# A change to a kernel

A Trainium2 kernel in raw Bass. Each change is traced through the code before it is run; then its result is given, and at the end why.

## The inputs

From the reference program:

~~~python
kernel_name = 'mk_xattn_seq_d1_seqx_r4_661fa9'
~~~

The reference program's inputs, by name, type and shape:

~~~text
x: float32 [32, 256, 256]
ctx_768: float32 [32, 256, 192]
L0_xattn_Wq1: float32 [256, 1024]
L0_xattn_Wk1: float32 [256, 1024]
L0_xattn_Wv1: float32 [256, 1024]
L0_xattn_Wo1: float32 [1024, 256]
L0_xattn_bo1: float32 [256]
L0_xattn_Wq2: float32 [256, 1024]
L0_xattn_Wk2: float32 [192, 1024]
L0_xattn_Wv2: float32 [192, 1024]
L0_xattn_Wo2: float32 [1024, 256]
L0_xattn_bo2: float32 [256]
L0_xattn_Wp: float32 [256, 2048]
L0_xattn_bp: float32 [2048]
L0_xattn_W2: float32 [1024, 256]
L0_xattn_b2: float32 [256]
L0_xattn_g1: float32 [256]
L0_xattn_be1: float32 [256]
L0_xattn_g2: float32 [256]
L0_xattn_be2: float32 [256]
L0_xattn_g3: float32 [256]
L0_xattn_be3: float32 [256]
~~~

## The kernel

This version passes the check below. Parts that the changes do not touch are left out, as marked.

~~~python
from contextlib import ExitStack
import concourse.bass as bass
from concourse import mybir
F32 = mybir.dt.float32
F32R = mybir.dt.float32r
ALU = mybir.AluOpType
ACT = mybir.ActivationFunctionType
AX_X = mybir.AxisListType.X
P = 128
DIM = 256
KT = DIM // P
SEQ = 256
TT = SEQ // P
HEADS = 16
DHEAD = 64
INNER = HEADS * DHEAD
PAIRS = HEADS // 2
CTX = 192
FF = 4 * DIM
EPS = 1e-5
SCALE = DHEAD ** -0.5
HEAD_ROWS = (slice(0, DHEAD), slice(DHEAD, P))
RING = 4
SCORES, EXPS, NORMED, TURNED, LOADED, WEIGHTED, PROJECTED = 1, 2, 3, 4, 6, 6, 8
QUAD = 32
QUADS = P // QUAD
TURN = 2 * TT * TT * QUAD
TURN_CONTEXT, TURN_H = 2, 4
V_COLS = INNER // 4
FIRST, LOOP, LAST, DRAIN = range(4)
def counts(c):
    return not isinstance(c, int) or c > 0
def sequences(nc, eng, n, step):
    for p in range(0, PAIRS, 2):
        step(0, p, FIRST)
    with nc.Fori(1, n - 1, engines=[eng.engine], hint_back_edge=True) as b:
        for p in range(0, PAIRS, 2):
            step(b, p, LOOP)
    for p in range(0, PAIRS, 2):
        step(n - 1, p, LAST)
    for p in range(0, PROJECTED, 2):
        step(n, p, DRAIN)
def alive(part, p, lag):
    return p >= lag if part == FIRST else p < lag if part == DRAIN else True
def make_identity(nc, pool, ident, made):
    pool.memset(ident[:], 0.0).then_inc(made, 1)
    pool.wait_ge(made, 1)
    pool.affine_select(out=ident[:], in_=ident[:], compare_op=ALU.not_equal, fill=1.0, base=0,
                       pattern=[[-1, P]], channel_multiplier=1).then_inc(made, 1)
WEIGHTS = ("wq", "wk", "wv", "wo")
W_COLS = KT * INNER
class AttentionWeights:
    def __init__(self, buffer, loaded, sources, prefetched):
        self.buffer, self.loaded, self.prefetched = buffer, loaded, prefetched
        self.sources = dict(zip(WEIGHTS, sources))
    def raw(self, w):
        i = WEIGHTS.index(w)
        return self.buffer[:, i * W_COLS:(i + 1) * W_COLS]
    def count(self, w):
        return 48 if self.sources[w].shape[0] == CTX else 16
# ... lines 61 to 75 left out
    def load(self, sp):
        sp.dma_start(self.raw_wp, self.wp.rearrange("(k p) n -> p k n", p=P)).then_inc(self.loaded["wp"], 16)
        sp.dma_start(self.raw_w2, self.w2.rearrange("(k p) n -> p k n", p=P)).then_inc(self.loaded["w2"], 16)
def attention(nc, tag, x_in, ctx_in, x_out, weights, bo, gamma, beta, prefetch, yout, y_stored, before):
    n = x_in.shape[0]
    cross = ctx_in is not None
    with ExitStack() as es:
        def sb(name, shape, dt):
            return es.enter_context(nc.sbuf_tensor(tag + name, shape, dt))
        def bank(name, banks=1):
            return es.enter_context(nc.psum_tensor(tag + name, [P, banks * 512], F32))
        def sem(name):
            return es.enter_context(nc.semaphore(tag + name))
# ... lines 89 to 113 left out
            c_t = sb("c_t", [P, KT, SEQ], F32)
            c_hi = sb("c_hi", [P, KT, SEQ], F32R)
# ... lines 116 to 122 left out
        turns = nc.dram_tensor(tag + "turns", [PAIRS, QUADS, QUAD, QUADS, TURN], F32).ap()
# ... lines 124 to 132 left out
        ps_misc = bank("ps_misc")
# ... lines 134 to 154 left out
        c_transposed = sem("c_transposed")
        c_t_ready = sem("c_t_ready")
        c_hi_ready = sem("c_hi_ready")
        c_ready = sem("c_ready")
# ... lines 159 to 162 left out
        v_ready = sem("v_ready")
# ... lines 164 to 169 left out
        turn_stored = [sem("turn_stored0"), sem("turn_stored1")]
        turn_loaded = [sem(f"turn_loaded{i}") for i in range(RING)]
        pv_done = sem("pv_done")
        o_hi_ready = sem("o_hi_ready")
        o_ready = sem("o_ready")
        wo_done = sem("wo_done")
        y_added = sem("y_added")
        def rows(seq):
            return seq.rearrange("(t p) d -> p t d", p=P)
        def stored_count(b, q):
            return 16 * QUADS * (PAIRS // 2 * b + q // 2 + 1)
        block = es.enter_context(nc.Block())
        @block.sync
        def _(sp):
            def load_context(b):
                c = rows(ctx_in[b])
                sp.dma_start(ct[:, :, 0:CTX], c).then_inc(ctx_loaded, 16)
                sp.dma_start(ct[:, :, CTX:DIM], c[:, :, P:CTX]).then_inc(ctx_loaded, 16)
            sp.dma_start(xt[:], rows(x_in[0])).then_inc(x_loaded, 16)
            if cross:
                load_context(0)
            if not weights.prefetched:
                weights.load(sp)
            def load_next(b):
                sp.wait_ge(xnorm_ready, b)
                sp.dma_start(xt[:], rows(x_in[b])).then_inc(x_loaded, 16)
                if cross:
                    sp.wait_ge(c_transposed, b)
                    load_context(b)
            def load_residual(b):
                sp.dma_start(xres[:], rows(x_in[b])).then_inc(residual_loaded, 16)
            def store(b):
                sp.wait_ge(y_added, b + 1)
                sp.dma_start(rows(x_out[b]), yout[:]).then_inc(y_stored, 16)
            def store_turn(b, p):
                s = PAIRS * b + p - TURNED
                slot = (p - TURNED) % PAIRS
                sp.wait_ge(turned, s + 1)
                for i in range(QUADS):
                    sp.dma_start(turns[slot, :, :, i].rearrange("j k n -> k j n"),
                                 blocks[QUAD * i:QUAD * (i + 1), slot % 2].rearrange("k (j n) -> k j n", j=QUADS)
                                 ).then_inc(turn_stored[slot % 2], 16)
            def load_turn(b, p):
                slot = (p - LOADED) % PAIRS
                sp.wait_ge(turn_stored[slot % 2], stored_count(b, p - LOADED))
                sp.dma_start(probs_t[:, slot % RING], turns[slot].rearrange("j k i n -> (j k) (i n)")
                             ).then_inc(turn_loaded[slot % RING], 16)
            def step(b, p, part):
                for pair in (p, p + 1):
                    if alive(part, pair, LOADED):
                        load_turn(b, pair)
                if part in (FIRST, LOOP) and p == 0:
                    load_next(b + 1)
                for pair in (p, p + 1):
                    if alive(part, pair, TURNED):
                        store_turn(b, pair)
                if part == FIRST and p == 2:
                    prefetch(sp)
                if part in (LOOP, LAST) and p == 6:
                    store(b - 1)
                    sp.wait_ge(y_stored, 16 * b)
                    load_residual(b)
            load_residual(0)
            if before is not None:
                sp.wait_ge(before, 16 * n)
            sequences(nc, sp, n, step)
            store(n - 1)
        @block.gpsimd
        def _(pool):
# ... lines 239 to 242 left out
            def norm_power(b):
                pool.wait_ge(meanvar_ready, TT * (b + 1))
                if counts(c := b):
                    pool.wait_ge(xnorm_ready, c)
                pool.tensor_tensor(var_eps[:], meanvar[:, :, 1], eps[:], ALU.add).then_inc(var_ready, 1)
                pool.wait_ge(var_ready, b + 1)
                pool.tensor_tensor(rstd[:], var_eps[:], minus_half[:], ALU.pow).then_inc(rstd_ready, 1)
            def norm_apply(b):
                pool.wait_ge(rstd_ready, b + 1)
                if counts(c := b):
                    pool.wait_ge(h_transposed, c)
                mean = meanvar[:, :, 0:1].to_broadcast([P, TT, DIM])
                pool.tensor_tensor(xnorm[:], xt[:], mean, ALU.subtract).then_inc(centred, 1)
                pool.wait_ge(centred, b + 1)
                pool.tensor_tensor(xnorm[:], xnorm[:], rstd[:].unsqueeze(2).to_broadcast([P, TT, DIM]),
                                   ALU.mult).then_inc(xnorm_ready, 1)
            def low_h(b):
                pool.wait_ge(h_hi_ready, b + 1)
                pool.tensor_tensor(h_lo[:], h_t[:], h_hi[:].bitcast(F32), ALU.subtract).then_inc(h_ready, 1)
            def low_context(b):
                pool.wait_ge(c_hi_ready, b + 1)
                pool.wait_ge(h_ready, b + 1)
                pool.tensor_tensor(c_lo[:], c_t[:, 0], c_hi[:, 0].bitcast(F32), ALU.subtract).then_inc(c_ready, 1)
            def residual(b):
                pool.wait_ge(residual_loaded, 16 * (b + 1))
                bias = bo_row[:].unsqueeze(1).to_broadcast([P, TT, DIM])
                pool.tensor_tensor(xres[:], xres[:], bias, ALU.add).then_inc(xres_ready, 1)
            def normalise(b, p):
                s = PAIRS * b + p - NORMED
                slot = (p - NORMED) % RING
                pool.wait_ge(inv_ready, s + 1)
                scale = row_inv[:, slot].unsqueeze(2).to_broadcast([P, 2 * TT, SEQ])
                tile = probs[:, slot % 2].rearrange("p h t k -> p (h t) k")
                pool.tensor_tensor(tile, tile, scale, ALU.mult).then_inc(probs_ready, 1)
            def step(b, p, part):
                for pair in (p, p + 1):
                    if alive(part, pair, NORMED):
                        normalise(b, pair)
                if part != FIRST and p == 0:
                    residual(b - 1)
                if part in (FIRST, LOOP) and p == 2:
                    norm_power(b + 1)
                    norm_apply(b + 1)
                if part in (FIRST, LOOP) and p == 6:
                    low_h(b + 1)
                    if cross:
                        low_context(b + 1)
            norm_power(0)
            norm_apply(0)
            low_h(0)
            if cross:
                low_context(0)
            pool.wait_ge(h_ready, 1)
            pool.wait_ge(w_hi_ready, 4)
            pool.tensor_tensor(w_lo["wo"][:], weights.raw("wo"), w_hi["wo"][:].bitcast(F32),
                               ALU.subtract).then_inc(wo_ready, 1)
            pool.wait_ge(consts_loaded, 48)
            sequences(nc, pool, n, step)
        @block.scalar
        def _(act):
# ... lines 303 to 306 left out
            def weight_high(w):
                act.wait_ge(weights.loaded[w], weights.count(w))
                act.activation(w_hi[w][:], weights.raw(w), ACT.Copy,
                               scale=SCALE if w == "wq" else 1.0).then_inc(w_hi_ready, 1)
            def exps(s, slot, h):
                act.wait_ge(neg_max_ready, 2 * s + h + 1)
                if counts(c := s - 1):
                    act.wait_ge(turned, c)
                for t in range(TT):
                    i = TT * h + t
                    last = act.activation(probs[:, slot % 2, h, t], scores[:, slot % 2, h, t], ACT.Exp,
                                          bias=neg_max[:, slot % 2, i:i + 1],
                                          accum_out=row_sum[:, slot, i:i + 1])
                last.then_inc(exps_done, 1)
            def scale_shift(b):
                act.wait_ge(h_transposed, b + 1)
                if counts(c := b):
                    act.wait_ge(h_ready, c)
                for k in range(KT):
                    last = act.activation(h_t[:, k], ps_misc[:, k * SEQ:(k + 1) * SEQ], ACT.Identity,
                                          bias=beta_c[:, k:k + 1], scale=gamma_c[:, k:k + 1])
                last.then_inc(h_t_ready, 1)
            def high_h(b):
                act.wait_ge(h_t_ready, b + 1)
                if counts(c := PAIRS * b):
                    act.wait_ge(qk_done, c)
                if counts(c := PAIRS // 2 * b):
                    act.wait_ge(v_done, c)
                act.activation(h_hi[:], h_t[:], ACT.Copy).then_inc(h_hi_ready, 1)
            def high_context(b):
                act.wait_ge(c_t_ready, b + 1)
                if counts(c := PAIRS * b):
                    act.wait_ge(qk_done, c)
                if counts(c := PAIRS // 2 * b):
                    act.wait_ge(v_done, c)
                act.activation(c_hi[:], c_t[:], ACT.Copy).then_inc(c_hi_ready, 1)
            def copy_v(b, p):
                quarter = p // 2
                act.wait_ge(v_done, PAIRS // 2 * b + quarter + 1)
                if counts(c := PAIRS * (b - 1) + p + 2):
                    act.wait_ge(pv_done, c)
                act.activation(v[:, :, quarter * V_COLS:(quarter + 1) * V_COLS],
                               ps_misc[:].rearrange("p (t n) -> p t n", n=V_COLS), ACT.Copy).then_inc(v_ready, 1)
            def high_o(b, p):
                act.wait_ge(pv_done, PAIRS * b + p - PROJECTED + 2)
                act.activation(o_hi[:].rearrange("p s q -> p (s q)"), ps_o[:], ACT.Copy).then_inc(o_hi_ready, 1)
            def high_parts(g, p):
                act.wait_ge(qk_done, g + 1)
                if counts(c := g - 1):
                    act.wait_ge(scores_done, c)
                act.activation(qk_hi[:, p % 2], ps_qk[:], ACT.Copy).then_inc(qk_hi_ready, 1)
            def step(b, p, part):
                g = PAIRS * b + p
                if alive(part, p, PROJECTED):
                    high_o(b, p)
                if part != DRAIN:
                    high_parts(g, p)
                if alive(part, p, EXPS):
                    for h in range(2):
                        exps(g - EXPS, (p - EXPS) % RING, h)
                if part != DRAIN:
                    copy_v(b, p)
                    if part in (FIRST, LOOP) and p == TURN_H:
                        scale_shift(b + 1)
                    if part in (FIRST, LOOP) and p == 6:
                        high_h(b + 1)
                        if cross:
                            high_context(b + 1)
                    high_parts(g + 1, p + 1)
                if alive(part, p + 1, EXPS):
                    for h in range(2):
                        exps(g + 1 - EXPS, (p + 1 - EXPS) % RING, h)
            weight_high("wq")
            weight_high("wk")
            act.wait_ge(consts_loaded, 48)
            scale_shift(0)
            high_h(0)
            if cross:
                high_context(0)
            weight_high("wv")
            weight_high("wo")
            sequences(nc, act, n, step)
        @block.vector
        def _(dve):
            def norm_stats(b):
                dve.wait_ge(x_loaded, 16 * (b + 1))
                for t in range(TT):
                    nc.vector.bn_stats(stats[:, t], xt[:, t]).then_inc(stats_ready, 1)
                dve.wait_ge(stats_ready, TT * (b + 1))
                nc.vector.memset(pause[:], 0.0)
                for t in range(TT):
                    nc.vector.bn_aggr(meanvar[:, t], stats[:, t]).then_inc(meanvar_ready, 1)
            def context_copy(b):
                dve.wait_ge(c_transposed, b + 1)
                nc.vector.tensor_copy(c_t[:].rearrange("p k q -> p (k q)"), ps_misc[:]).then_inc(c_t_ready, 1)
            def output(b):
                dve.wait_ge(wo_done, PAIRS * (b + 1))
                dve.wait_ge(xres_ready, b + 1)
                nc.vector.tensor_tensor(yout[:].rearrange("p t d -> p (t d)"), ps_y[:],
                                        xres[:].rearrange("p t d -> p (t d)"), ALU.add).then_inc(y_added, 1)
            def low_context(b):
                dve.wait_ge(c_hi_ready, b + 1)
                nc.vector.tensor_tensor(c_hi[64:P, 1], c_t[64:P, 1], c_hi[64:P, 1].bitcast(F32),
                                        ALU.subtract).then_inc(c_ready, 1)
            def maxima(s, slot, h):
                r = slice(TT * h, TT * h + TT)
                dve.wait_ge(scores_done, s + 1)
                nc.vector.tensor_reduce(neg_max[:, slot, r], scores[:, slot, h], AX_X, ALU.max,
                                        negate=True).then_inc(neg_max_ready, 1)
            def low_parts(g, p):
                slot = p % 2
                dve.wait_ge(qk_hi_ready, g + 1)
                if counts(c := g - 1):
                    dve.wait_ge(scores_done, c)
                nc.vector.tensor_tensor(qk_lo[:, slot], ps_qk[:], qk_hi[:, slot].bitcast(F32),
                                        ALU.subtract).then_inc(qk_ready, 1)
            def turn(b, p):
                s = PAIRS * b + p - TURNED
                slot = (p - TURNED) % 2
                dve.wait_ge(probs_ready, s + 1)
                if counts(c := stored_count(b, p - TURNED - 2)):
                    dve.wait_ge(turn_stored[slot], c)
                nc.vector.transpose(blocks[:, slot].rearrange("p (j a q) -> p a j q", j=QUADS, q=QUAD),
                                    probs[:, slot].rearrange("p h t (k j q) -> p (h t k) j q", j=QUADS, q=QUAD)
                                    ).then_inc(turned, 1)
            def inverse(b, p):
                s = PAIRS * b + p - NORMED
                slot = (p - NORMED) % RING
                dve.wait_ge(exps_done, 2 * s + 2)
                nc.vector.reciprocal(row_inv[:, slot], row_sum[:, slot]).then_inc(inv_ready, 1)
            def low_o(b, p):
                dve.wait_ge(o_hi_ready, PAIRS // 2 * b + (p - PROJECTED) // 2 + 1)
                nc.vector.tensor_tensor(o_lo[:].rearrange("p s q -> p (s q)"), ps_o[:],
                                        o_hi[:].rearrange("p s q -> p (s q)").bitcast(F32),
                                        ALU.subtract).then_inc(o_ready, 1)
            def step(b, p, part):
                g = PAIRS * b + p
                if alive(part, p, NORMED):
                    inverse(b, p)
                if alive(part, p, PROJECTED):
                    low_o(b, p)
                if alive(part, p, TURNED):
                    turn(b, p)
                if part != DRAIN:
                    low_parts(g, p)
                if part != FIRST and p == 6:
                    output(b - 1)
                if alive(part, p + 1, TURNED):
                    turn(b, p + 1)
                if alive(part, p + 1, NORMED):
                    inverse(b, p + 1)
                if part in (FIRST, LOOP) and p == 2:
                    norm_stats(b + 1)
                if alive(part, p, SCORES):
                    maxima(g - SCORES, (p - SCORES) % 2, 0)
                if part != DRAIN:
                    low_parts(g + 1, p + 1)
                if part in (FIRST, LOOP) and p == TURN_CONTEXT and cross:
                    context_copy(b + 1)
                if alive(part, p, SCORES):
                    maxima(g - SCORES, (p - SCORES) % 2, 1)
                if part in (FIRST, LOOP) and p == 6 and cross:
                    low_context(b + 1)
                if alive(part, p + 1, SCORES):
                    for h in range(2):
                        maxima(g + 1 - SCORES, (p + 1 - SCORES) % 2, h)
            norm_stats(0)
            if cross:
                context_copy(0)
            for i, w in enumerate(("wq", "wk", "wv")):
                if w == "wv" and cross:
                    low_context(0)
                dve.wait_ge(w_hi_ready, i + 1)
                if w == "wq":
                    nc.vector.scalar_tensor_tensor(w_lo[w][:], weights.raw(w), SCALE, w_hi[w][:].bitcast(F32),
                                                   ALU.mult, ALU.subtract).then_inc(w_ready, 1)
                else:
                    nc.vector.tensor_tensor(w_lo[w][:], weights.raw(w), w_hi[w][:].bitcast(F32),
                                            ALU.subtract).then_inc(w_ready, 1)
            sequences(nc, dve, n, step)
        @block.tensor
        def _(pe):
# ... lines 489 to 509 left out
            def project_v(b, p, part):
                quarter = p // 2
                if counts(c := PAIRS // 2 * b + quarter):
                    pe.wait_ge(v_ready, c)
                if cross and part in (FIRST, LOOP) and p == TURN_CONTEXT + 2:
                    pe.wait_ge(c_t_ready, b + 2)
                if part in (FIRST, LOOP) and p == TURN_H + 2:
                    pe.wait_ge(h_t_ready, b + 2)
                if part == FIRST and p == 0:
                    pe.wait_ge(w_ready, 3)
                passes = list(terms(not cross, "wv"))
                for t in range(TT):
                    for j, (a, m) in enumerate(passes):
                        last = nc.tensor.matmul(ps_misc[:, t * V_COLS:(t + 1) * V_COLS], a[:, t * P:(t + 1) * P],
                                                m[:, quarter * V_COLS:(quarter + 1) * V_COLS],
                                                start=j == 0, stop=j == len(passes) - 1)
                last.then_inc(v_done, 1)
# ... lines 527 to 532 left out
            def transpose_h(b):
                pe.wait_ge(xnorm_ready, b + 1)
                if counts(c := PAIRS // 2 * b - 1):
                    pe.wait_ge(v_ready, c)
                if cross:
                    pe.wait_ge(c_t_ready, b + 1)
                transposes(xnorm, h_transposed)
            def transpose_context(b):
                pe.wait_ge(ctx_loaded, 32 * (b + 1))
                if counts(c := PAIRS // 2 * b - 2):
                    pe.wait_ge(v_ready, c)
                transposes(ct, c_transposed)
            def project_qk(b, p):
                pe.wait_ge(h_hi_ready, b + 1)
                if counts(c := PAIRS * b + p):
                    pe.wait_ge(qk_ready, c)
                project_pair(ps_qk[:, 0:SEQ], p, True, "wq", b + 1 if p == 0 else None)
                if cross:
                    pe.wait_ge(c_ready, 2 * (b + 1))
                project_pair(ps_qk[:, SEQ:2 * SEQ], p, not cross, "wk").then_inc(qk_done, 1)
            def score(b, p):
                s = PAIRS * b + p - SCORES
                slot = (p - SCORES) % 2
                pe.wait_ge(qk_ready, s + 1)
                if counts(c := 2 * (s - 1)):
                    pe.wait_ge(exps_done, c)
                passes = ((qk_hi, qk_hi), (qk_lo, qk_hi), (qk_hi, qk_lo))
                for i, (q, k) in enumerate(passes):
                    for t in range(TT):
                        for h in range(2):
                            rows = HEAD_ROWS[h]
                            last = nc.tensor.matmul(scores[:, slot, h, t], q[rows, slot, t * P:(t + 1) * P],
                                                    k[rows, slot, SEQ:2 * SEQ], start=i == 0 and t == 0,
                                                    stop=i == len(passes) - 1 and t == TT - 1,
                                                    skip_group_check=True)
                last.then_inc(scores_done, 1)
            def weigh(b, p):
                q = (p - WEIGHTED) % PAIRS
                seq = b if p >= WEIGHTED else b - 1
                pe.wait_ge(v_ready, PAIRS // 2 * seq + q // 2 + 1)
                if counts(c := PAIRS // 2 * b + (p - WEIGHTED) // 2):
                    pe.wait_ge(o_ready, c)
                slot = (p - WEIGHTED) % RING
                pe.wait_ge(turn_loaded[slot], 16 * (PAIRS // RING * b + (p - WEIGHTED) // RING + 1))
                turned_t = probs_t[:, slot].rearrange("p (i h t k q) -> p h k t i q", h=2, t=TT, k=TT, q=QUAD)
                half = q % 2
                for k in range(TT):
                    for h in range(2):
                        c = (2 * q + h) * DHEAD
                        last = nc.tensor.matmul(
                            ps_o[DHEAD * h:DHEAD * (h + 1), half * SEQ:(half + 1) * SEQ],
                            v[:, k, c:c + DHEAD], turned_t[:, h, k], start=k == 0 and half == 0,
                            stop=k == TT - 1 and half == 1, skip_group_check=True)
                last.then_inc(pv_done, 1)
            def project_out(b, p):
                q = p % PAIRS
                if q == 0:
                    pe.wait_ge(wo_ready, 1)
                pe.wait_ge(o_ready, PAIRS // 2 * b + (p - PROJECTED) // 2 + 1)
                for t in range(TT):
                    for i, (a, m) in enumerate(((o_hi, wo_hi), (o_lo, wo_hi), (o_hi, wo_lo))):
                        last = nc.tensor.matmul(ps_y[:, t * DIM:(t + 1) * DIM], a[:, q % 2, t * P:(t + 1) * P],
                                                m[:, q], start=q == 0 and t == 0 and i == 0,
                                                stop=q == PAIRS - 1 and t == TT - 1 and i == 2,
                                                skip_group_check=True)
                last.then_inc(wo_done, 1)
            def step(b, p, part):
                if part != DRAIN:
                    project_qk(b, p)
                    project_v(b, p, part)
                for pair in (p, p + 1):
                    if alive(part, pair, PROJECTED):
                        project_out(b, pair)
                if part != DRAIN:
                    project_qk(b, p + 1)
                if part in (FIRST, LOOP) and p == TURN_CONTEXT and cross:
                    transpose_context(b + 1)
                if part in (FIRST, LOOP) and p == TURN_H:
                    transpose_h(b + 1)
                for pair in (p, p + 1):
                    if alive(part, pair, SCORES):
                        score(b, pair)
                for pair in (p, p + 1):
                    if alive(part, pair, WEIGHTED):
                        weigh(b, pair)
            pe.wait_ge(ident_made, 2)
            if cross:
                transpose_context(0)
            transpose_h(0)
            pe.wait_ge(w_ready, 2)
            sequences(nc, pe, n, step)
GROUP = 2
GT = GROUP * TT
GTOK = GROUP * SEQ
HT = FF // P
WP_PARTS = (slice(FF, FF + 512), slice(0, 512), slice(FF + 512, 2 * FF), slice(512, FF))
DOWN = 2
def feed_forward(nc, tag, x_in, x_out, weights, bp, b2, gamma, beta, before):
    n = x_in.shape[0] // GROUP
    with ExitStack() as es:
        def sb(name, shape, dt):
            return es.enter_context(nc.sbuf_tensor(tag + name, shape, dt))
        def bank(name, banks=1):
            return es.enter_context(nc.psum_tensor(tag + name, [P, banks * 512], F32))
        def sem(name):
            return es.enter_context(nc.semaphore(tag + name))
# ... lines 639 to 674 left out
        y_stored = sem("y_stored")
# ... lines 676 to 695 left out
        def rows(group):
            return group.rearrange("(t p) d -> p t d", p=P)
        def groups(eng, step):
            for j in range(HT):
                step(0, 0, j, FIRST)
# ... lines 701 to 711 left out
        def _(sp):
            def load(b, parity):
# ... lines 714 to 716 left out
                sp.dma_start(xt[:, parity], rows(x_in[b])).then_inc(x_loaded[parity], 16)
            def store(b):
                sp.wait_ge(y_added, 2 * (b + 1))
                sp.dma_start(rows(x_out[b]), yout[:]).then_inc(y_stored, 16)
            load(0, 0)
            sp.wait_ge(before, 16 * GROUP * n)
# ... lines 723 to 731 left out
            for b in range(n - 3, n):
                store(b)
            sp.wait_ge(y_stored, 16 * n)
        @block.gpsimd
        def _(pool):
# ... lines 737 to 739 left out
            def norm_power(b):
                pool.wait_ge(var_ready, b + 1)
                if counts(c := b):
                    pool.wait_ge(xnorm_ready, c)
                pool.tensor_tensor(rstd[:], var_eps[:], minus_half[:], ALU.pow).then_inc(rstd_ready, 1)
            def residual(b, parity):
                pool.wait_ge(x_loaded[parity], 8 * (b - parity) + 16)
                if counts(c := 2 * b):
                    pool.wait_ge(y_added, c)
                if counts(c := 16 * b):
                    pool.wait_ge(y_stored, c)
                bias = b2_row[:].unsqueeze(1).to_broadcast([P, GT, DIM])
                pool.tensor_tensor(xres[:], xt[:, parity], bias, ALU.add).then_inc(xres_ready, 1)
# ... lines 753 to 762 left out
        def _(act):
# ... lines 764 to 769 left out
            for cols in WP_PARTS:
                act.activation(wp_hi[:, :, cols], weights.raw_wp[:, :, cols], ACT.Copy).then_inc(w_hi_ready, 1)
            act.wait_ge(weights.loaded["w2"], 16)
            act.activation(w2_hi[:], weights.raw_w2, ACT.Copy).then_inc(w_hi_ready, 1)
            act.wait_ge(consts_loaded, 64)
            def step(b, parity, j, part):
                if part == DRAIN:
                    return
                i = HT * b + j
                slot = j % 2
                act.wait_ge(gate_done, i + 1)
                if counts(c := i - 1):
                    act.wait_ge(gated_ready, c)
                act.activation(gelu[:, slot], ps_gate[slot][:], ACT.Gelu,
                               bias=bp_c[:, HT + j:HT + j + 1]).then_inc(gelu_ready, 1)
                act.wait_ge(gated_ready, i + 1)
                if counts(c := i - 1):
                    act.wait_ge(down_done, c)
                act.activation(u_hi[:, slot], gated[:, slot], ACT.Copy).then_inc(u_hi_ready, 1)
            groups(act, step)
        @block.vector
        def _(dve):
            def norm_stats(b, parity):
                dve.wait_ge(x_loaded[parity], 8 * (b - parity) + 16)
                for t in range(GT):
                    nc.vector.bn_stats(stats[:, t], xt[:, parity, t]).then_inc(stats_ready, 1)
                dve.wait_ge(stats_ready, GT * (b + 1))
                nc.vector.memset(pause[:], 0.0)
                for t in range(GT):
                    nc.vector.bn_aggr(meanvar[:, t], stats[:, t]).then_inc(meanvar_ready, 1)
                dve.wait_ge(meanvar_ready, GT * (b + 1))
                nc.vector.tensor_scalar(var_eps[:], meanvar[:, :, 1], EPS, None, ALU.add).then_inc(var_ready, 1)
            def norm_apply(b, parity):
                dve.wait_ge(rstd_ready, b + 1)
                if counts(c := b):
                    dve.wait_ge(h_transposed, c)
                for t in range(GT):
                    last = nc.vector.tensor_scalar(xnorm[:, t], xt[:, parity, t], meanvar[:, t, 0:1], rstd[:, t:t + 1],
                                                   ALU.subtract, ALU.mult)
                last.then_inc(xnorm_ready, 1)
            def scale_shift(b):
                dve.wait_ge(h_transposed, b + 1)
                for k in range(KT):
                    last = nc.vector.tensor_scalar(h_t[:, k], ps_ht[:, k * GTOK:(k + 1) * GTOK], gamma_c[:, k:k + 1],
                                                   beta_c[:, k:k + 1], ALU.mult, ALU.add)
                last.then_inc(h_t_ready, 1)
            def split_h(b, parity):
                dve.wait_ge(h_t_ready, b + 1)
                if counts(c := HT * (b - 1)):
                    dve.wait_ge(a_done, c)
                nc.vector.tensor_copy(h_hi[:, parity], h_t[:]).then_inc(h_hi_ready, 1)
                dve.wait_ge(h_hi_ready, b + 1)
                nc.vector.tensor_tensor(h_lo[:, parity], h_t[:], h_hi[:, parity].bitcast(F32),
                                        ALU.subtract).then_inc(h_ready, 1)
            norm_stats(0, 0)
            norm_apply(0, 0)
            for i, cols in enumerate(WP_PARTS):
# ... lines 827 to 831 left out
                nc.vector.tensor_tensor(wp_lo[:, :, cols], weights.raw_wp[:, :, cols], wp_hi[:, :, cols].bitcast(F32),
                                        ALU.subtract).then_inc(w_ready, 1)
            dve.wait_ge(w_hi_ready, len(WP_PARTS) + 1)
            nc.vector.tensor_tensor(w2_lo[:], weights.raw_w2, w2_hi[:].bitcast(F32), ALU.subtract).then_inc(w_ready, 1)
            def step(b, parity, j, part):
                i = HT * b + j
                slot = j % 2
                if part != DRAIN:
                    dve.wait_ge(a_done, i + 1)
                    dve.wait_ge(gelu_ready, i + 1)
                    if counts(c := i - 1):
                        dve.wait_ge(u_ready, c)
                    nc.vector.scalar_tensor_tensor(gated[:, slot], ps_a[slot][:], bp_c[:, j:j + 1], gelu[:, slot],
                                                   ALU.add, ALU.mult).then_inc(gated_ready, 1)
                if j == DOWN - 1 and part != FIRST:
                    dve.wait_ge(down_done, HT * b)
                    dve.wait_ge(xres_ready, b)
                    for half in range(2):
                        r = slice(half * TT, (half + 1) * TT)
                        nc.vector.tensor_tensor(yout[:, r].rearrange("p t d -> p (t d)"),
                                                ps_y[:, half * 512:(half + 1) * 512],
                                                xres[:, r].rearrange("p t d -> p (t d)"),
                                                ALU.add).then_inc(y_added, 1)
                if part != DRAIN:
                    dve.wait_ge(u_hi_ready, i + 1)
                    if counts(c := i - 1):
                        dve.wait_ge(down_done, c)
                    nc.vector.tensor_tensor(u_lo[:, slot], gated[:, slot], u_hi[:, slot].bitcast(F32),
                                            ALU.subtract).then_inc(u_ready, 1)
                if part in (FIRST, LOOP):
                    if j == 2:
                        norm_stats(b + 1, 1 - parity)
                    if j == 3:
                        norm_apply(b + 1, 1 - parity)
                    if j == 5:
                        scale_shift(b + 1)
                    if j == 6:
                        split_h(b + 1, 1 - parity)
            groups(dve, step)
        @block.tensor
        def _(pe):
            def transpose_h(b):
                pe.wait_ge(xnorm_ready, b + 1)
                if counts(c := b):
                    pe.wait_ge(h_t_ready, c)
                for k in range(KT):
                    for t in range(GT):
                        last = nc.tensor.transpose(ps_ht[:, k * GTOK + t * P:k * GTOK + (t + 1) * P],
                                                   xnorm[:, t, k * P:(k + 1) * P], ident[:])
                last.then_inc(h_transposed, 1)
            def up(out, column, parity, done):
# ... lines 883 to 885 left out
                last.then_inc(done, 1)
            def step(b, parity, j, part):
                i = HT * b + j
                slot = j % 2
                if part != DRAIN:
                    pe.wait_ge(h_ready, b + 1)
                    if part == FIRST and j % 4 == 0:
                        pe.wait_ge(w_ready, 2 * (j // 4 + 1))
                    if counts(c := i - 1):
                        pe.wait_ge(gelu_ready, c)
                    up(ps_gate[slot][:], FF + j * P, parity, gate_done)
                    if counts(c := i - 1):
                        pe.wait_ge(gated_ready, c)
                    up(ps_a[slot][:], j * P, parity, a_done)
                if alive(part, j, DOWN):
                    q = (j - DOWN) % HT
                    pe.wait_ge(u_ready, i - DOWN + 1)
                    if part == FIRST and q == 0:
                        pe.wait_ge(w_ready, len(WP_PARTS) + 1)
                    if q == 0:
                        if counts(c := 2 * b):
                            pe.wait_ge(y_added, c)
                    for t in range(GT):
                        for s, (a, m) in enumerate(((u_hi, w2_hi), (u_lo, w2_hi), (u_hi, w2_lo))):
                            last = nc.tensor.matmul(ps_y[:, t * DIM:(t + 1) * DIM], a[:, q % 2, t * P:(t + 1) * P],
                                                    m[:, q], start=q == 0 and t % 2 == 0 and s == 0,
                                                    stop=q == HT - 1 and t % 2 == 1 and s == 2,
                                                    skip_group_check=True)
                    last.then_inc(down_done, 1)
                if part in (FIRST, LOOP) and j == 4:
                    transpose_h(b + 1)
# ... lines 917 to 919 left out
_W = "L0_xattn_"
_INS = ["x", "ctx_768"] + [_W + w for w in (
    "Wq1", "Wk1", "Wv1", "Wo1", "bo1", "Wq2", "Wk2", "Wv2", "Wo2", "bo2", "Wp", "bp", "W2", "b2",
    "g1", "be1", "g2", "be2", "g3", "be3")]
def block_program(nc, a, out):
    x1 = nc.dram_tensor("after_self_attention", a["x"].shape, F32).ap()
    x2 = nc.dram_tensor("after_cross_attention", a["x"].shape, F32).ap()
    w = {k[len(_W):]: v for k, v in a.items() if k.startswith(_W)}
    with ExitStack() as es:
        raw = [es.enter_context(nc.sbuf_tensor(f"raw{i}", [P, len(WEIGHTS) * W_COLS], F32)) for i in range(2)]
        def loaded(tag, names):
            return {k: es.enter_context(nc.semaphore(f"{tag}loaded_{k}")) for k in names}
# ... lines 932 to 934 left out
        yout = [es.enter_context(nc.sbuf_tensor(f"yout{i}", [P, TT, DIM], F32)) for i in range(2)]
        stored = [es.enter_context(nc.semaphore(tag + "y_stored")) for tag in ("self_", "cross_")]
# ... lines 937 to 941 left out
def kernel(**inputs):
# ... lines 943 to 947 left out
    for name in _INS:
        arrays["in_" + name] = np.ascontiguousarray(inputs[name])
        aps[name] = nc.dram_tensor("in_" + name, arrays["in_" + name].shape, F32, kind="ExternalInput").ap()
    out = nc.dram_tensor("out", arrays["in_x"].shape, F32, kind="ExternalOutput").ap()
# ... lines 952 to 955 left out
~~~

## The check

Each version is built for the chip and then run in the instruction-level simulator with its race detector on. The run must end, and the outputs must be finite and agree with the reference within bounds. A version can fail by a data race, a semaphore race, a deadlock, NaN or inf, wrong values, a read of memory that it has not written, or a refusal by the build. The simulator fills memory that was never written with NaN and refuses most reads of bytes that still belong to an earlier tile.

## Change 1, to the kernel above

~~~diff
--- before.py
+++ after.py
@@ -21,7 +21,7 @@
 SCALE = DHEAD ** -0.5
 HEAD_ROWS = (slice(0, DHEAD), slice(DHEAD, P))
 RING = 4
-SCORES, EXPS, NORMED, TURNED, LOADED, WEIGHTED, PROJECTED = 1, 2, 3, 4, 6, 6, 8
+SCORES, EXPS, NORMED, TURNED_EVEN, TURNED_ODD, LOADED, WEIGHTED, PROJECTED, SUMMED = 2, 2, 2, 2, 4, 6, 8, 8, 16
 QUAD = 32
 QUADS = P // QUAD
 TURN = 2 * TT * TT * QUAD
@@ -31,15 +31,17 @@
 def counts(c):
     return not isinstance(c, int) or c > 0
 def sequences(nc, eng, n, step):
-    for p in range(0, PAIRS, 2):
-        step(0, p, FIRST)
-    with nc.Fori(1, n - 1, engines=[eng.engine], hint_back_edge=True) as b:
+    for b in range(2):
+        for p in range(0, PAIRS, 2):
+            step(b, p, FIRST)
+    with nc.Fori(2, n - 1, engines=[eng.engine], hint_back_edge=True) as b:
         for p in range(0, PAIRS, 2):
             step(b, p, LOOP)
     for p in range(0, PAIRS, 2):
         step(n - 1, p, LAST)
     for p in range(0, PROJECTED, 2):
         step(n, p, DRAIN)
+    step(n + 1, 0, DRAIN)
 def alive(part, p, lag):
     return p >= lag if part == FIRST else p < lag if part == DRAIN else True
 def make_identity(nc, pool, ident, made):
@@ -176,6 +178,10 @@
         y_added = sem("y_added")
         def rows(seq):
             return seq.rearrange("(t p) d -> p t d", p=P)
+        def live(part, b, p, lag):
+            if part == FIRST:
+                return PAIRS * b + p >= lag
+            return PAIRS * (b - n) + p < lag if part == DRAIN else True
         def stored_count(b, q):
             return 16 * QUADS * (PAIRS // 2 * b + q // 2 + 1)
         block = es.enter_context(nc.Block())
@@ -201,9 +207,9 @@
             def store(b):
                 sp.wait_ge(y_added, b + 1)
                 sp.dma_start(rows(x_out[b]), yout[:]).then_inc(y_stored, 16)
-            def store_turn(b, p):
-                s = PAIRS * b + p - TURNED
-                slot = (p - TURNED) % PAIRS
+            def store_turn(b, p, lag):
+                s = PAIRS * b + p - lag
+                slot = (p - lag) % PAIRS
                 sp.wait_ge(turned, s + 1)
                 for i in range(QUADS):
                     sp.dma_start(turns[slot, :, :, i].rearrange("j k n -> k j n"),
@@ -216,19 +222,20 @@
                              ).then_inc(turn_loaded[slot % RING], 16)
             def step(b, p, part):
                 for pair in (p, p + 1):
-                    if alive(part, pair, LOADED):
+                    if live(part, b, pair, LOADED):
                         load_turn(b, pair)
                 if part in (FIRST, LOOP) and p == 0:
                     load_next(b + 1)
-                for pair in (p, p + 1):
-                    if alive(part, pair, TURNED):
-                        store_turn(b, pair)
-                if part == FIRST and p == 2:
+                if p == 2 and live(part, b, p, SUMMED):
+                    store(b - 2)
+                    sp.wait_ge(y_stored, 16 * (b - 1))
+                    load_residual(b - 1)
+                if live(part, b, p + 1, TURNED_ODD):
+                    store_turn(b, p + 1, TURNED_ODD)
+                if live(part, b, p, TURNED_EVEN):
+                    store_turn(b, p, TURNED_EVEN)
+                if part == FIRST and b == 0 and p == 2:
                     prefetch(sp)
-                if part in (LOOP, LAST) and p == 6:
-                    store(b - 1)
-                    sp.wait_ge(y_stored, 16 * b)
-                    load_residual(b)
             load_residual(0)
             if before is not None:
                 sp.wait_ge(before, 16 * n)
@@ -263,6 +270,8 @@
                 pool.wait_ge(c_hi_ready, b + 1)
                 pool.wait_ge(h_ready, b + 1)
                 pool.tensor_tensor(c_lo[:], c_t[:, 0], c_hi[:, 0].bitcast(F32), ALU.subtract).then_inc(c_ready, 1)
+                pool.tensor_tensor(c_hi[64:P, 1], c_t[64:P, 1], c_hi[64:P, 1].bitcast(F32),
+                                   ALU.subtract).then_inc(c_ready, 1)
             def residual(b):
                 pool.wait_ge(residual_loaded, 16 * (b + 1))
                 bias = bo_row[:].unsqueeze(1).to_broadcast([P, TT, DIM])
@@ -275,18 +284,18 @@
                 tile = probs[:, slot % 2].rearrange("p h t k -> p (h t) k")
                 pool.tensor_tensor(tile, tile, scale, ALU.mult).then_inc(probs_ready, 1)
             def step(b, p, part):
-                for pair in (p, p + 1):
-                    if alive(part, pair, NORMED):
-                        normalise(b, pair)
-                if part != FIRST and p == 0:
-                    residual(b - 1)
-                if part in (FIRST, LOOP) and p == 2:
+                if part != DRAIN and p == 0 and counts(b):
+                    low_h(b)
+                    if cross:
+                        low_context(b)
+                if part in (FIRST, LOOP) and p == 4:
                     norm_power(b + 1)
                     norm_apply(b + 1)
-                if part in (FIRST, LOOP) and p == 6:
-                    low_h(b + 1)
-                    if cross:
-                        low_context(b + 1)
+                if p == 6 and live(part, b, p, PROJECTED):
+                    residual(b - 1)
+                for pair in (p, p + 1):
+                    if live(part, b, pair, NORMED):
+                        normalise(b, pair)
             norm_power(0)
             norm_apply(0)
             low_h(0)
@@ -326,6 +335,9 @@
                     last = act.activation(h_t[:, k], ps_misc[:, k * SEQ:(k + 1) * SEQ], ACT.Identity,
                                           bias=beta_c[:, k:k + 1], scale=gamma_c[:, k:k + 1])
                 last.then_inc(h_t_ready, 1)
+            def context_copy(b):
+                act.wait_ge(c_transposed, b + 1)
+                act.activation(c_t[:].rearrange("p k q -> p (k q)"), ps_misc[:], ACT.Copy).then_inc(c_t_ready, 1)
             def high_h(b):
                 act.wait_ge(h_t_ready, b + 1)
                 if counts(c := PAIRS * b):
@@ -357,25 +369,29 @@
                 act.activation(qk_hi[:, p % 2], ps_qk[:], ACT.Copy).then_inc(qk_hi_ready, 1)
             def step(b, p, part):
                 g = PAIRS * b + p
-                if alive(part, p, PROJECTED):
+                even, odd = (p - EXPS) % RING, (p + 1 - EXPS) % RING
+                if part != DRAIN and p == 0 and counts(b):
+                    high_h(b)
+                    if cross:
+                        high_context(b)
+                if part in (FIRST, LOOP) and p == TURN_CONTEXT + 2 and cross:
+                    context_copy(b + 1)
+                if part in (FIRST, LOOP) and p == TURN_H + 2:
+                    scale_shift(b + 1)
+                if live(part, b, p, EXPS):
+                    for h in range(2):
+                        exps(g - EXPS, even, h)
+                if live(part, b, p, PROJECTED):
                     high_o(b, p)
+                if live(part, b, p + 1, EXPS):
+                    exps(g + 1 - EXPS, odd, 0)
                 if part != DRAIN:
                     high_parts(g, p)
-                if alive(part, p, EXPS):
-                    for h in range(2):
-                        exps(g - EXPS, (p - EXPS) % RING, h)
+                if live(part, b, p + 1, EXPS):
+                    exps(g + 1 - EXPS, odd, 1)
                 if part != DRAIN:
                     copy_v(b, p)
-                    if part in (FIRST, LOOP) and p == TURN_H:
-                        scale_shift(b + 1)
-                    if part in (FIRST, LOOP) and p == 6:
-                        high_h(b + 1)
-                        if cross:
-                            high_context(b + 1)
                     high_parts(g + 1, p + 1)
-                if alive(part, p + 1, EXPS):
-                    for h in range(2):
-                        exps(g + 1 - EXPS, (p + 1 - EXPS) % RING, h)
             weight_high("wq")
             weight_high("wk")
             act.wait_ge(consts_loaded, 48)
@@ -404,10 +420,6 @@
                 dve.wait_ge(xres_ready, b + 1)
                 nc.vector.tensor_tensor(yout[:].rearrange("p t d -> p (t d)"), ps_y[:],
                                         xres[:].rearrange("p t d -> p (t d)"), ALU.add).then_inc(y_added, 1)
-            def low_context(b):
-                dve.wait_ge(c_hi_ready, b + 1)
-                nc.vector.tensor_tensor(c_hi[64:P, 1], c_t[64:P, 1], c_hi[64:P, 1].bitcast(F32),
-                                        ALU.subtract).then_inc(c_ready, 1)
             def maxima(s, slot, h):
                 r = slice(TT * h, TT * h + TT)
                 dve.wait_ge(scores_done, s + 1)
@@ -420,11 +432,11 @@
                     dve.wait_ge(scores_done, c)
                 nc.vector.tensor_tensor(qk_lo[:, slot], ps_qk[:], qk_hi[:, slot].bitcast(F32),
                                         ALU.subtract).then_inc(qk_ready, 1)
-            def turn(b, p):
-                s = PAIRS * b + p - TURNED
-                slot = (p - TURNED) % 2
+            def turn(b, p, lag):
+                s = PAIRS * b + p - lag
+                slot = (p - lag) % 2
                 dve.wait_ge(probs_ready, s + 1)
-                if counts(c := stored_count(b, p - TURNED - 2)):
+                if counts(c := stored_count(b, p - lag - 2)):
                     dve.wait_ge(turn_stored[slot], c)
                 nc.vector.transpose(blocks[:, slot].rearrange("p (j a q) -> p a j q", j=QUADS, q=QUAD),
                                     probs[:, slot].rearrange("p h t (k j q) -> p (h t k) j q", j=QUADS, q=QUAD)
@@ -441,41 +453,33 @@
                                         ALU.subtract).then_inc(o_ready, 1)
             def step(b, p, part):
                 g = PAIRS * b + p
-                if alive(part, p, NORMED):
+                if live(part, b, p, SCORES):
+                    for h in range(2):
+                        maxima(g - SCORES, 0, h)
+                if live(part, b, p + 1, TURNED_ODD):
+                    turn(b, p + 1, TURNED_ODD)
+                if live(part, b, p, SCORES):
+                    maxima(g + 1 - SCORES, 1, 0)
                     inverse(b, p)
-                if alive(part, p, PROJECTED):
+                    maxima(g + 1 - SCORES, 1, 1)
+                if p == 0 and live(part, b, p, SUMMED):
+                    output(b - 2)
+                if live(part, b, p, PROJECTED):
                     low_o(b, p)
-                if alive(part, p, TURNED):
-                    turn(b, p)
                 if part != DRAIN:
                     low_parts(g, p)
-                if part != FIRST and p == 6:
-                    output(b - 1)
-                if alive(part, p + 1, TURNED):
-                    turn(b, p + 1)
-                if alive(part, p + 1, NORMED):
+                if live(part, b, p, SCORES):
                     inverse(b, p + 1)
+                if live(part, b, p, TURNED_EVEN):
+                    turn(b, p, TURNED_EVEN)
                 if part in (FIRST, LOOP) and p == 2:
                     norm_stats(b + 1)
-                if alive(part, p, SCORES):
-                    maxima(g - SCORES, (p - SCORES) % 2, 0)
                 if part != DRAIN:
                     low_parts(g + 1, p + 1)
-                if part in (FIRST, LOOP) and p == TURN_CONTEXT and cross:
-                    context_copy(b + 1)
-                if alive(part, p, SCORES):
-                    maxima(g - SCORES, (p - SCORES) % 2, 1)
-                if part in (FIRST, LOOP) and p == 6 and cross:
-                    low_context(b + 1)
-                if alive(part, p + 1, SCORES):
-                    for h in range(2):
-                        maxima(g + 1 - SCORES, (p + 1 - SCORES) % 2, h)
             norm_stats(0)
             if cross:
                 context_copy(0)
             for i, w in enumerate(("wq", "wk", "wv")):
-                if w == "wv" and cross:
-                    low_context(0)
                 dve.wait_ge(w_hi_ready, i + 1)
                 if w == "wq":
                     nc.vector.scalar_tensor_tensor(w_lo[w][:], weights.raw(w), SCALE, w_hi[w][:].bitcast(F32),
@@ -568,10 +572,7 @@
                 last.then_inc(scores_done, 1)
             def weigh(b, p):
                 q = (p - WEIGHTED) % PAIRS
-                seq = b if p >= WEIGHTED else b - 1
-                pe.wait_ge(v_ready, PAIRS // 2 * seq + q // 2 + 1)
-                if counts(c := PAIRS // 2 * b + (p - WEIGHTED) // 2):
-                    pe.wait_ge(o_ready, c)
+                pe.wait_ge(v_ready, PAIRS // 2 * (b - 1) + q // 2 + 1)
                 slot = (p - WEIGHTED) % RING
                 pe.wait_ge(turn_loaded[slot], 16 * (PAIRS // RING * b + (p - WEIGHTED) // RING + 1))
                 turned_t = probs_t[:, slot].rearrange("p (i h t k q) -> p h k t i q", h=2, t=TT, k=TT, q=QUAD)
@@ -597,24 +598,25 @@
                                                 skip_group_check=True)
                 last.then_inc(wo_done, 1)
             def step(b, p, part):
+                for pair in (p, p + 1):
+                    if live(part, b, pair, SCORES):
+                        score(b, pair)
+                for pair in (p, p + 1):
+                    if live(part, b, pair, WEIGHTED):
+                        weigh(b, pair)
                 if part != DRAIN:
                     project_qk(b, p)
                     project_v(b, p, part)
-                for pair in (p, p + 1):
-                    if alive(part, pair, PROJECTED):
-                        project_out(b, pair)
+                if live(part, b, p, PROJECTED):
+                    project_out(b, p)
                 if part != DRAIN:
                     project_qk(b, p + 1)
                 if part in (FIRST, LOOP) and p == TURN_CONTEXT and cross:
                     transpose_context(b + 1)
                 if part in (FIRST, LOOP) and p == TURN_H:
                     transpose_h(b + 1)
-                for pair in (p, p + 1):
-                    if alive(part, pair, SCORES):
-                        score(b, pair)
-                for pair in (p, p + 1):
-                    if alive(part, pair, WEIGHTED):
-                        weigh(b, pair)
+                if live(part, b, p + 1, PROJECTED):
+                    project_out(b, p + 1)
             pe.wait_ge(ident_made, 2)
             if cross:
                 transpose_context(0)
~~~

### Trace

1. Hunks in order.
   - Lags: SCORES, EXPS, NORMED, TURNED_EVEN = 2, TURNED_ODD = 4, LOADED = 6, WEIGHTED = PROJECTED = 8, SUMMED = 16.
   - `sequences`: FIRST covers b = 0 and 1, the loop starts at 2, and `step(n + 1, 0, DRAIN)` is added. `live` counts pairs across sequences.
   - Sync: `store_turn` takes a lag, the odd pair before the even; `store(b - 2)` and `load_residual(b - 1)` move to p == 2 (xres, yout, `y_stored`).
   - Pool: a second `c_hi[64:P, 1]` subtract; low_h and low_context move to p 0 of their own sequence, norm to p 4, residual to p 6.
   - Scalar: gains `context_copy` (ps_misc, c_t); high_h and high_context move to p 0, scale_shift to p 6; exps are interleaved with high_o and high_parts.
   - Vector: loses `low_context`; reorders maxima, turn, inverse, low_o, output.
   - Tensor: score and weigh go first; weigh loses its `o_ready` wait; project_out is split around project_qk.

2. Turn order. With g = 8b + p, a vector step does `turn(b, p + 1, TURNED_ODD)` (pair g-3), then `turn(b, p, TURNED_EVEN)` (pair g-2). At g = 2: pair 0. At g = 4: pairs 1, 2. At g = 8: 5, 6. In drain, (n,0) does 8n-3 and 8n-2, and (n,2) does 8n-1. The `turned` counts rise in order, and sync stores in the same order.

3. Does a step deadlock? The even exps (g-2) need `turned` >= g-3, met at vector step g-2. The odd exps (g-1) need pair g-3, turned right after the even maxima. `inverse(b, p)` needs only the even exps, which scalar does first. The first odd maxima precedes that inverse, so scalar then reaches `exps(..., 0)` and `high_parts(g, p)`. After `maxima(..., 1, 1)` comes `exps(..., 1)`, then the odd inverse. The even turn needs pool's normalise, whose input is ready. Pool's `norm_power(b+1)` at p 4 uses statistics from p 2. No cycle appears.

4. scores, neg_max, probs. `score` waits `exps_done` 2(s-1), so pair s-2 has left its slot. `maxima` of s follows that score, so neg_max slot s%2 is free. `exps` waits `turned` s-1, covering pair s-2 in probs. These close.

5. ps_misc and c_t. transpose_context(b+1) at (b,2) waits `v_ready` 4b+2; scalar copies at p 4 before copy_v, and project_v(b,4) waits `c_t_ready` b+2. transpose_h at (b,4) waits `v_ready` 4b+3, and project_v(b,6) waits `h_t_ready` b+2. Pool's last c_t read raises `c_ready` to 2(b+1), which project_qk(b,0) awaits before the transpose at (b,2) releases the next copy. The in-place c_hi subtract is SBUF only and follows `c_hi_ready`, so it is legal for pool.

6. ps_o without the `o_ready` wait in weigh. project_out(b,p) in the same tensor step waits `o_ready` 4b + (p-8)//2 + 1 before the next weigh is issued, so both ps_o readers are finished. v: copy_v(b,p) waits `pv_done` 8(b-1)+p+2, the pairs just weighed.

7. ps_y, xres, yout. output(b-2) at (b,0) stands before low_o(b,0), whose `o_ready` gates the project_out that restarts ps_y; the Trainium skill describes VectorE's queue as strict FIFO. residual(1) at (2,6) waits 32 from `load_residual(1)` at (2,2), after output(0) and its store. In drain, (n,2) stores n-2 and loads n-1, (n,6) adds the bias, (n+1,0) outputs, and `store(n - 1)` follows. Closed.

8. probs_t: who says a slot is free? `load_turn` at step g writes pairs g-6 and g-5 into slots holding g-10 and g-9, now weighed at tensor step g-2 (lag 8). Sync has no wait on `pv_done`; its only wait there is `turn_stored`. In the steady state the previous sync step waited for even pair g-4 in `turned`. That turn stands after `low_o` at vector step g-2, which waits `o_hi_ready`, which follows `pv_done` for g-10 and g-9. The slot is proven free through that even turn. At g = 10 the link is low_o at step 8, which is live. Closed for FIRST, LOOP and LAST.

9. The same question in DRAIN.
   - At (n,2): loading 8n-4 and 8n-3 over 8n-8 and 8n-7 relies on even turn 8n-2 at (n,0), after low_o(n,0). Ordered.
   - At (n,4): `live` gives 4 < 6 and 5 < 6, so 8n-2 and 8n-1 are loaded into slots 2 and 3, over 8n-6 and 8n-5. Those are weighed at tensor step (n,2). The preceding sync step (n,2) has no even store, because 2 < 2 is false. Its last turn wait is `turned` >= 8n, for odd pair 8n-1.
   - Vector step (n,2) issues that odd turn before `low_o(b, p)`. Its prerequisites are probs_ready 8n and turn_stored of 8n-3; the vector work before it reaches only low_o(n,0), which proves pairs 8n-8 and 8n-7.

10. Can another wait close the gap? `store(n-2)` waits `y_added` n-1, raised by output(n-2) at (n,0), and `y_stored` follows that. probs_ready 8n comes from pool (n,0) after vector's (n,0) inverse. `turn_stored` depends on those same turns. None depends on tensor's weigh(n,2) or weigh(n,3). The old order issued low_o(n,2) before both turns at (n,2), so `turned` 8n did imply `pv_done` for 8n-6 and 8n-5. The reorder removed that link.

11. The consequence: `sp.dma_start(probs_t[:, slot % RING], ...)` for 8n-2 and 8n-1 has no order against the matmuls reading `turned_t` in the same slots.

12. Left-out lines: the bodies of transposes, terms, project_pair and the prefetch callback are unseen; no finding rests on them.

13. Weighing. The main loop and its counts close, with no deadlock or illegal operand found. The drain load at (n,4) rewrites two probs_t slots with no happens-before edge from their last readers. Timing may usually put the weigh first, but nothing enforces it, and the race detector looks for that edge. The forecast is a data race on probs_t in the drain of the first attention.

Verdict before the run: it fails with a data race (chance of passing: 12 in 100).

### Result

The version failed with a data race.

~~~text
RaceCondition: Single-core race (core 0)
WRITE(self_probs_t) without proper synchronization with prior op READ(self_probs_t) which is PE instruction #10309, but this WRITE is only synchronized with PE instructions through #10296. The current op is SDMA packets on HWDGE queue of SP (qSPDynamicHW) engines 0,1,2,3,4,5,6,7,8,9,10,11,12,13,14,15 (#1385 on engine 0).
Prior Instruction I-3231 :  PE Matmult wait:S[self_turn_loaded2]>=1008 out=[dt.float32@self_ps_o_set:[[512, 64], [1, 256]]] in=[dt.float32@self_probs_t_set+2048:[[4096, 128], [64, 2], [256, 4], [1, 32]], dt.float32@self_v_set+256:[[2048, 128], [1, 64]]] start_tensor_calc=True stop_tensor_calc=False tile_size=(128, 64) tile_position=(0, 0) 
Current Instruction I-365 :  SP DMACopy wait:S[self_turn_stored0]>=8192 out=[dt.float32@self_probs_t_set+2048:[[4096, 128], [1, 1024]]] in=[dt.float32@self_turns_set+786432:[[1024, 128], [1, 1024]]] queue=qSPDynamicHW mode=Copy oob_is_err=True cce_op=AluOpType.bypass single_packet=False ant_dge_precooked=True  update:S[self_turn_loaded2]+=16
~~~

## Trying a fix

Steps 9 to 11 found it. `turn_loaded2` >= 1008 marks the read of pair 250; `turn_stored0` >= 8192 marks the load of pair 254, so n = 32 and the load is the one at (n,4). The repair needs a `pv_done` wait for the pair RING earlier.

~~~diff
--- before.py
+++ after.py
@@ -218,4 +218,6 @@
             def load_turn(b, p):
                 slot = (p - LOADED) % PAIRS
+                if counts(c := PAIRS * b + p - LOADED - RING + 1):
+                    sp.wait_ge(pv_done, c)
                 sp.wait_ge(turn_stored[slot % 2], stored_count(b, p - LOADED))
                 sp.dma_start(probs_t[:, slot % RING], turns[slot].rearrange("j k i n -> (j k) (i n)")
~~~

Pair 254 now waits for `pv_done` 251 and pair 255 for 252, so the matmuls on both slots, and the earlier loads that `weigh` awaited, come first. The awaited weighs stand two tensor steps back and need only older loads, so no cycle appears, and elsewhere the wait states an order already implied. The remaining risk is a second fault hidden behind this one, in the drain or the second attention. Chance of passing: 88 in 100.

The patched version failed with a data race.

~~~text
RaceCondition: Serialization hazard (Pool instruction with Q7 core 4 reading SBUF partitions 64-79 then Pool instruction with Q7 core 0 reading SBUF partitions 64-79): the earlier instruction is Pool instruction #468 and engine Pool is only synchronized with Pool instructions through #467 when the current instruction issues; two Q7 cores both reading, or both writing, the same 16 SBUF partitions at the same time can corrupt data and hang the Pool engine (seen on trn2 hardware). Make the Pool engine wait for the earlier instruction's completion before it issues the current one.
Earlier instruction:
I-3760 :  PL TensorTensor wait:S[cross_h_ready]>=1 out=[dt.float32r@cross_c_lo_set:[[256, 128], [1, 256]]] in=[dt.float32@cross_c_t_set:[[512, 128], [1, 256]], dt.float32@cross_c_hi_set:[[512, 128], [1, 256]]] op=AluOpType.subtract  update:S[cross_c_ready]++1
Current instruction:
[cut]
~~~

### A second try, on top of the first

The message no longer reports `self_probs_t`; the run has reached the cross attention, where another fault shows. The earlier instruction is the `c_lo` subtract of `low_context(0)`: `cross_h_ready` >= 1, all 128 partitions, so core 4 reads 64-79. The current one is cut off; the next Pool instruction in the code is the `c_hi[64:P, 1]` subtract that change 1 moved from vector to Pool. Its operands start at partition 64, so core 0 reads 64-79. Pool is synchronised through #467 only, and #468 is the earlier one. After `low_context(0)` the full-width `w_lo["wo"]` subtract, and in the steps `normalise`, meets the same slip the other way, with no wait on `c_ready`. The repair needs a completion wait on each side: `c_ready` 2b+1, then 2b+2. Inside `low_context` they cover every caller and keep the work on Pool.

~~~diff
--- before.py
+++ after.py
@@ -273,6 +273,8 @@
                 pool.wait_ge(h_ready, b + 1)
                 pool.tensor_tensor(c_lo[:], c_t[:, 0], c_hi[:, 0].bitcast(F32), ALU.subtract).then_inc(c_ready, 1)
+                pool.wait_ge(c_ready, 2 * b + 1)
                 pool.tensor_tensor(c_hi[64:P, 1], c_t[64:P, 1], c_hi[64:P, 1].bitcast(F32),
                                    ALU.subtract).then_inc(c_ready, 1)
+                pool.wait_ge(c_ready, 2 * (b + 1))
             def residual(b):
                 pool.wait_ge(residual_loaded, 16 * (b + 1))
~~~

Pool alone now raises `c_ready`, twice for each b, so 2b+1 means that the `c_lo` subtract has finished and 2b+2 that the half-width one has. Tensor still waits for 2(b+1). Each wait needs only the Pool instruction just before it, so no deadlock arises, and both partition-split changes are fenced. No other printed Pool compute operand starts off partition 0. A further fault in the cross loop, not reached so far, is the remaining risk. Chance of passing: 87 in 100.

The patched version passed the check.

The run confirms both waits together: the detector reports nothing more in either attention, though the patched version was not run on a chip. Together with the `pv_done` wait they cure both faults and keep the change's order and its move to Pool. One detail of the first try needs correcting: the weighs that `load_turn` awaits stand one tensor step back, as (n,2) does before (n,4), and not two. Pool gives up the overlap of its `c_lo` and `c_hi` subtracts, and of the latter with its next instruction. No run tested the `wait_ge` after the `c_hi` subtract alone, so its need is not proven by a run.

## Why change 1 failed

For `probs_t`, the code decides: a DMA that rewrites a slot needs a wait that follows the slot's last readers. Before the change, `low_o` stood ahead of both turns, so the wait on `turned` carried that order. A chip can be harmed too: no semaphore wait holds the DMA back until those matmuls are done, so it may overwrite probabilities still being read (not run).

The second rule is Pool's. The Q7 cores are counted from the operand's start partition, so a full-width operand and one that starts at 64 give the same 16 partitions to different cores. The hazard is real on trn2. Before the change the half-width subtract ran on Vector, where the Q7 cores play no part.

The trace in hindsight. The forecast was right about the first fault. Step 9 decided it, with step 10 ruling out the other waits, and the message puts it in the drain of the first attention. Step 13's "Timing may usually put the weigh first" is a guess.

The trace missed the second fault. Step 5 found the in-place `c_hi` subtract "legal for pool" from its memory and `c_hi_ready`, but did not ask which Q7 core serves its partitions, nor what orders it against the Pool instructions on either side. Step 13's "The main loop and its counts close" is therefore false for the cross attention, where `low_context` and the `normalise` after it meet the same hazard in the loop. The first fault hid this until its repair. Step 12 names some of the left-out lines, and neither finding rests on them.

To carry over. When a reorder or lag change leaves a ring slot protected only through another engine's issue order, retrace that chain separately for the drain, where the step that carried the proof may no longer be live. When work moves to Pool, compare its operands' start partitions with those of every Pool instruction, before or after it, from which no completion wait separates it.
